# A change to a kernel

A Trainium2 kernel in raw Bass for eight cores. Each change is traced through the code before it is run; then its result is given, and at the end why.

## The inputs

From the reference program:

~~~python
kernel_name = 'mk_vit_tower_d1_tok_img256_r4_15c676'
~~~

The reference program's inputs, by name, type and shape, before any split over the cores:

~~~text
x: float32 [32, 64, 64, 64]
L0_tok_ln_q_w: float32 [64]
L0_tok_ln_q_b: float32 [64]
L0_tok_Wq: float32 [64, 64]
L0_tok_ln_kv_w: float32 [64]
L0_tok_ln_kv_b: float32 [64]
L0_tok_Wkv: float32 [128, 64]
L0_tok_proj_w: float32 [64, 64]
L0_tok_proj_b: float32 [64]
L0_attn_f_in_proj_w: float32 [256, 64]
L0_attn_f_in_proj_b: float32 [256]
L0_attn_f_x_proj_w: float32 [384, 128]
L0_attn_f_x_proj_b: float32 [384]
L0_attn_f_dt_bias: float32 [128]
L0_attn_f_A_log: float32 [128, 16]
L0_attn_f_D_skip: float32 [128]
L0_attn_f_out_proj_w: float32 [64, 128]
L0_attn_f_out_proj_b: float32 [64]
L0_attn_b_in_proj_w: float32 [256, 64]
L0_attn_b_in_proj_b: float32 [256]
L0_attn_b_x_proj_w: float32 [384, 128]
L0_attn_b_x_proj_b: float32 [384]
L0_attn_b_dt_bias: float32 [128]
L0_attn_b_A_log: float32 [128, 16]
L0_attn_b_D_skip: float32 [128]
L0_attn_b_out_proj_w: float32 [64, 128]
L0_attn_b_out_proj_b: float32 [64]
L0_attn_norm_w: float32 [64]
L0_attn_norm_b: float32 [64]
L0_attn_conv_w: float32 [64, 1, 3]
L0_attn_conv_b: float32 [64]
L0_ffn_gate_w: float32 [64, 16]
L0_ffn_gate_b: float32 [16]
L0_ffn_w1: float32 [16, 64, 128]
L0_ffn_w2: float32 [16, 64, 128]
L0_ffn_w3: float32 [16, 128, 64]
~~~

## The kernel

This version passes the check below. Parts that the changes do not touch are left out, as marked.

~~~python
from contextlib import contextmanager
import concourse.bass as bass
from concourse import mybir
F32 = mybir.dt.float32
F16 = mybir.dt.float16
BF16 = mybir.dt.bfloat16
ALU = mybir.AluOpType
ACT = mybir.ActivationFunctionType
AX = mybir.AxisListType
CORES = 8
BATCH, C, SIDE, STRIDE, HEADS = 32 // CORES, 64, 64, 4, 8
T = (SIDE // STRIDE) ** 2
N = STRIDE * STRIDE
PIX = N * T
HALVES = 2
STEPS = BATCH // HALVES
COLS = STEPS * T
DI, SN = 128, 16
SP = DI // HEADS
EXPERTS, HID = 16, 128
EPS = 1e-5
BANK = 512
CH = 2 * BANK
KCH = PIX // CH
RUNS = [("f", 0), ("f", 1), ("b", 0), ("b", 1)]
WIDE = HALVES * T
LANDINGS, DECAYS, STATES, HIDDENS = 8, 8, 16, 4
PAIRS = N // 2
PIECES = [(k, 2) for k in range(0, N - 2, 2)] + [(N - 2, 1), (N - 1, 1)]
PICKS = HALVES * T // 128
# ... lines 31 to 34 left out
    {"skip": 1, "out": 0, "centre": 1, "variance": 1, "gate": 2, "turn": 6},
]
ACT_AT = [
# ... lines 38 to 44 stand in the diff
    {"gated": 0, "scale": 1},
    {"gated": 0, "scale": 1},
    {"gated": 0, "add": 1, "scale": 2, "logits": 3, "second": 4, "tokens": 4, "weights": 5, "parts": 5},
]
POOL_AT = [
    {"dt": 2, "rest": 3, "low": 4},
# ... lines 51 to 55 left out
ACT_LAST = {"square": 3, "root": 6, "tokens": 8, "ratio": 12, "dispatch": 15}
DVE_LAST = {"gated": 1, "add": 3, "scale": 7, "logits": 9, "second": 10, "tokens": 12, "weights": 13, "parts": 14}
TQ = T // 4
PARTS = [("mean", 128), ("sum_c", 32), ("sum_d", 32), ("center", 128), ("ysel", 128), ("dup", 1),
# ... lines 60 to 70 left out
PACKED = _n
EARLY = AT["f_win"][0]
class Core:
    def __init__(self, nc):
        self.nc = nc
        self.sems = {}
        self.weights_in = nc.alloc_semaphore("weights_in")
        self.out_written = nc.alloc_semaphore("out_written")
        self.pack = nc.alloc_sbuf_tensor("pack", [128, PACKED], F32)
        self.bsel = nc.alloc_sbuf_tensor("bsel", [128, 4 * 128], F16)
# ... lines 81 to 83 left out
        self.wk = nc.alloc_sbuf_tensor("wk_folded", [128, 128], F32)
        self.wv = nc.alloc_sbuf_tensor("wv_folded", [128, 128], F32)
        self.cols = nc.alloc_sbuf_tensor("cols", [128, 16], F32)
        self.neg_a = nc.alloc_sbuf_tensor("neg_a", [128, 2 * SP], F32)
# ... lines 88 to 90 left out
        self.w_raw = nc.alloc_sbuf_tensor("w_raw", [128, 2 * EXPERTS * HID], F32)
# ... lines 92 to 97 left out
    def p(self, name, i=0, w=None):
        at, width = AT[name]
        return self.pack[:, at + i:at + i + (width if w is None else w)]
# ... lines 101 to 111 left out
    def take(self, words, dtype=F32):
        at, self.used = self.used, self.used + words
        assert self.used <= self.arena_words, self.used
        view = self.arena[:, at:at + words]
        return view if dtype == F32 else view.bitcast(dtype)
    def bank(self, b, n=1):
        return self.psum[:, b * BANK:(b + n) * BANK]
def attention_and_tower(core, xin, params, bsel, rsel, psel, weights, out):
    nc, p, S = core.nc, core.p, core.sem
    xt = [core.take(PIX) for _ in range(STEPS)]
    scaled = core.take(3 * 128)
    xsq = core.take(PIX)
    kq = core.take(PIX)
    mean_t = core.take(8 * T)
    v = [core.take(PIX) for _ in range(STEPS)]
# ... lines 127 to 133 stand in the diff
    top, den, rden = (core.take(TQ) for _ in range(3))
    slot = [core.bank(0, 2), core.bank(2, 2)]
# ... lines 136 to 142 stand in the diff
    q_bias, o_bias = core.cols[:, 0:1], core.cols[:, 2:3]
    def bcast_n(view, n):
# ... lines 145 to 158 stand in the diff
        @block.sync
        def _(sp):
# ... lines 161 to 168 stand in the diff
            sp.dma_start(core.rsel[:, :], rsel).then_inc(S("late_params_in"), 16)
            sp.dma_start(core.psel[:, :], psel).then_inc(S("late_params_in"), 16)
            for kept, source in zip((core.w_raw, core.sel, core.w3), weights):
                sp.dma_start(kept[:, :], source).then_inc(core.weights_in, 16)
            tower_sync(sp, core, t, tower_sem, out)
        @block.gpsimd
        def _(pool):
            def mean(s, par):
                for c in range(KCH):
                    pool.wait_ge(S(f"x_in{s}_{c}"), 16)
                pool.wait_ge(S("rf_sum"), s)
                x = xt[par]
                pool.tensor_tensor(mean_t, x[:, 0:8 * T], x[:, 8 * T:16 * T], ALU.add).then_inc(S("mean_part"), 1)
                for i, n in enumerate((4, 2)):
                    pool.wait_ge(S("mean_part"), 3 * s + i - 2)
                    pool.tensor_tensor(mean_t[:, 0:n * T], mean_t[:, 0:n * T], mean_t[:, n * T:2 * n * T], ALU.add)\
                        .then_inc(S("mean_part"), 1)
                pool.wait_ge(S("mean_part"), 3 * s)
# ... lines 187 to 207 stand in the diff
            def pre_x(s, c):
                if s > 0 and c == 0:
                    act.wait_ge(S("sum_x2"), s)
                act.wait_ge(S(f"x_in{s}_{c}"), 16)
                act.activation(xsq[:, chunk(c)], xt[s][:, chunk(c)], ACT.Square).then_inc(S("x_sq"), 1)
            def pre_rf(s):
                act.wait_ge(S("rf_sum"), s + 1)
                act.activation(rf_sq, rf, ACT.Square, scale=1.0 / N).then_inc(S("rf_sq"), 1)
            def base(s):
                act.wait_ge(S("bias_o"), 1)
                act.activation(core.h[:, bass.ds(s * T, T)], rf, ACT.Identity, bias=o_bias, scale=1.0 / N)\
                   .then_inc(S("h_base"), 1)
            def pre_q_square(s):
                act.wait_ge(S("q_stats"), s + 1)
                act.activation(q_musq, small[:, 0:T], ACT.Square, scale=1.0 / N).then_inc(S("q_musq"), 1)
            def pre_q_rstd(s):
                act.wait_ge(S("q_var"), s + 1)
                act.activation(q_rstd, q_rstd, ACT.Ln, bias=EPS).then_inc(S("q_ln"), 1)
                act.wait_ge(S("q_ln"), s + 1)
                act.activation(q_rstd, q_rstd, ACT.Exp, scale=-0.5).then_inc(S("q_rstd"), 1)
            def pre_x_square(s):
                act.wait_ge(S("sum_x"), s + 1)
                if s > 0:
                    act.wait_ge(S("x_var"), s)
                act.activation(musq, rows, ACT.Square).then_inc(S("x_musq"), 1)
            def pre_x_rstd(s, par):
                act.wait_ge(S("x_var"), s + 1)
# ... lines 235 to 290 stand in the diff
                dve.wait_ge(S("x_in0_0"), 16)
                for c in range(1, KCH):
                    dve.wait_ge(S(f"x_in0_{c}"), 16)
                    if c > 1:
                        dve.wait_ge(S("mean_first"), c - 1)
                    dve.tensor_tensor(mean_t[:, 0:CH], xt[0][:, chunk(0)] if c == 1 else mean_t[:, 0:CH],
                                      xt[0][:, chunk(c)], ALU.add).then_inc(S("mean_first"), 1)
                dve.wait_ge(S("mean_first"), KCH - 1)
# ... lines 299 to 305 left out
                dve.tensor_scalar(scaled[:, 128:256], p("wk"), p("lnkv_w"), None, ALU.mult)
                dve.tensor_scalar(scaled[:, 256:384], p("wv"), p("lnkv_w"), None, ALU.mult).then_inc(S("fold_scaled"), 1)
# ... lines 308 to 313 left out
                dve.tensor_scalar(core.cols[:, 0:1], fold_cols[:, 0:1], C ** -0.5, None, ALU.mult).then_inc(S("folded"), 1)
            def fold_out_bias():
                dve.wait_ge(S("bias_o_mm"), 1)
                dve.tensor_tensor(core.cols[:, 2:3], fold_cols[:, 2:3], p("proj_b"), ALU.add).then_inc(S("bias_o"), 1)
            def fold_late():
# ... lines 319 to 326 left out
                dve.tensor_scalar(p("b_win"), p("b_win"), p("norm_w"), None, ALU.mult)
                dve.wait_ge(S("a_exp"), 1)
                dve.tensor_scalar(core.neg_a[:, :], core.neg_a[:, :], -1.0, None, ALU.mult).then_inc(S("folded"), 1)
            def pre_q_var(s):
                dve.wait_ge(S("q_musq"), s + 1)
                dve.tensor_tensor(q_rstd, small[:, T:2 * T], q_musq, ALU.subtract).then_inc(S("q_var"), 1)
# ... lines 333 to 342 stand in the diff
                dve.tensor_tensor(rstd[par], rows, musq, ALU.subtract).then_inc(S("x_var"), 1)
            def weigh_k(s, c):
                dve.wait_ge(S("k_mm"), KCH * s + c + 1)
                if c == 0:
                    dve.wait_ge(S("q_out"), s + 1)
# ... lines 348 to 366 stand in the diff
                if i == 3 and s > 0:
                    dve.wait_ge(S("o_mm"), s)
                dve.tensor_tensor(av_sum if i == 3 else w[:, 0:n], w[:, 0:n], w[:, n:2 * n], ALU.add)\
                   .then_inc(S("av_sum" if i == 3 else "av_part"), 1)
            def halve_last(s, w):
                dve.wait_ge(S("av"), KCH * (s + 1))
                late = by_n(w)[:, :, T // 2:T]
                dve.tensor_tensor(late[:, 0:8], late[:, 0:8], late[:, 8:16], ALU.add).then_inc(S("av_part"), 1)
                dve.wait_ge(S("av_half"), 2)
            def finish(s):
                dve.wait_ge(S("o_mm"), s + 1)
# ... lines 378 to 446 stand in the diff
            def quarters(weights, source):
                for half in range(2):
                    for g in range(4):
                        view = by_n(source)[:, half * 8:half * 8 + 8, g * TQ:(g + 1) * TQ]
                        mm = pe.matmul(rows[32 * g:32 * g + 32, half * BANK:(half + 1) * BANK], weights, view,
                                       start=True, stop=True)
                return mm
            def fold():
# ... lines 455 to 458 left out
                pe.matmul(fold_cols[:, 0:1], p("wq"), p("lnq_b"), start=True, stop=True)
                pe.matmul(fold_cols[:, 1:2], p("wv"), p("lnkv_b"), start=True, stop=True).then_inc(S("fold_mm"), 1)
            def fold_out_bias():
                pe.wait_ge(S("folded"), 1)
# ... lines 463 to 469 stand in the diff
                    mm = pe.matmul(late_folds[:, C + i:C + i + 1], p("b_win", at, 128), p("norm_b"), start=True, stop=True)
                mm.then_inc(S("late_fold_mm"), 1)
            def pre_q(s):
# ... lines 473 to 485 stand in the diff
                    pe.wait_ge(S("s_scaled"), s)
                quarters(p("sum_c"), xt[par]).then_inc(S("sum_x"), 1)
            def pre_sum_squares(s):
                pe.wait_ge(S("x_sq"), KCH * (s + 1))
                pe.wait_ge(S("x_musq"), s + 1)
                quarters(p("sum_c"), xsq).then_inc(S("sum_x2"), 1)
            def project(weights, source, dst):
                for b in range(2):
# ... lines 494 to 584 stand in the diff
        take = core.take
        self.w_high, self.w_low = (take(EXPERTS * HID, F16) for _ in range(2))
        self.square = [take(T) for _ in range(2)]
        self.rstd = [take(T) for _ in range(2)]
        self.xi, self.zs, self.bm, self.cm = ([take(WIDE)] for _ in range(4))
        self.soft, self.dt, self.dx, self.rest = (take(WIDE) for _ in range(4))
        self.parts = [take(WIDE // 2, BF16) for _ in range(3)]
        self.rows = [take(4 * WIDE // 2, BF16)]
        self.landing = take(LANDINGS * WIDE)
        self.decay = take(DECAYS * WIDE)
# ... lines 595 to 601 left out
        self.tokens = [take(WIDE // 2, F16) for _ in range(2)]
        self.first, self.second = (take(PICKS * EXPERTS) for _ in range(2))
        self.top, self.pick, self.second_top, self.gap = (take(PICKS) for _ in range(4))
        self.dispatch_parts = take(PICKS * EXPERTS, F16)
        self.dispatch = [take(T // 2, F16) for _ in range(2)]
# ... lines 607 to 618 left out
    def norm_banks(self, i):
        if i in (0, 1, 5):
            bank = {0: self.y_bank[0], 1: self.high_bank, 5: self.y_bank[1]}[i]
# ... lines 622 to 625 left out
    def route_banks(self, j):
        bank = self.y_bank[j]
        return bank[:, 0:PICKS * EXPERTS], bank.bitcast(F16)[0:4 * EXPERTS, BANK:BANK + T]
    def route_tiles(self, j):
        w = PICKS * EXPERTS
        bank = self.y_bank[j]
        score, key, sent = (bank[:, w * i:w * (i + 1)] for i in (1, 2, 3))
        top, weight, ratio = (bank[:, 3 * T // 2 + PICKS * i:3 * T // 2 + PICKS * (i + 1)] for i in range(3))
# ... lines 634 to 637 left out
    at = n * WIDE % view.shape[-1]
# ... lines 639 to 641 left out
def tower_tensor(pe, core, t, S):
# ... lines 643 to 660 left out
        at, bank = {"xi": (0, t.low_bank), "z": (256, t.z_bank[r])}[name]
# ... lines 662 to 664 left out
    def project_xi(r, name):
        d, _ = RUNS[r]
        i, bank, freed = {"dtp": (0, t.low_bank, "xi"), "b": (1, t.b_bank[r], "z" if r else "xi"), "c": (2, t.low_bank, "dt_relu")}[name]
        pe.wait_ge(S(freed), r + 1)
        pe.matmul(bank, p(d + "_wx", 128 * i, 128), t.xi[r % 2], start=True, stop=True).then_inc(S(f"{name}_mm"), 1)
# ... lines 670 to 687 left out
    def skip(r):
        d, _ = RUNS[r]
# ... lines 690 to 719 left out
    def turn_dispatch(j):
        pe.wait_ge(S("dispatch_parts"), 2 * j + 2)
        for i in range(T // 128):
            mm = pe.transpose(t.route_banks(j)[1][:, 128 * i:128 * i + 128], t.dispatch_parts[:, 64 * i:64 * i + 64],
                              core.sel[:, 2 * EXPERTS * 128:])
        mm.then_inc(S("turned"), 1)
    def expert_in(j, e):
        n = EXPERTS * j + e
# ... lines 728 to 734 stand in the diff
            if n == 0 and which == 1:
                pe.wait_ge(S("scan"), SP * 4)
            if n >= 2:
                pe.wait_ge(S(used), n - 1)
            pe.matmul(bank[n % 2], t.w_high[:, at:at + HID], t.tokens[j], start=True, stop=False)
            pe.matmul(bank[n % 2], t.w_low[:, at:at + HID], t.tokens[j], start=False, stop=True).then_inc(S(name), 1)
        if e == 0:
            pe.wait_ge(S("dispatch"), j + 1)
# ... lines 743 to 756 left out
    def first(k):
        if k == 0:
            centre(0)
        if k == 1:
            variance(0)
        if k == 2:
            project_in(0, "xi")
        if k == 3:
            project_xi(0, "dtp")
    def rest():
        centre(1)
        project_xi(0, "b")
        project_xi(0, "c")
        variance(1)
        project_in(0, "z")
        project_in(1, "xi")
        project_in(1, "z")
        for r in range(4):
            at = PE_AT[r]
# ... lines 776 to 827 left out
def tower_chain(engine, t, S):
    def add_dt(r):
        engine.wait_ge(S("dt_ln"), r + 1)
        engine.wait_ge(S("dt_relu"), r + 1)
        engine.tensor_tensor(t.dt, t.dt, t.soft, ALU.add).then_inc(S("dt"), 1)
    def times_xi(r):
        engine.wait_ge(S("dt"), r + 1)
        engine.wait_ge(S("xi"), r + 1)
        if r >= 1:
            engine.wait_ge(S("dx_part"), 3 * r)
        engine.tensor_tensor(t.dx, t.dt, t.xi[r % 2], ALU.mult).then_inc(S("dx"), 1)
    def part_rest(r):
        engine.wait_ge(S("dx_part"), 3 * r + 1)
        engine.tensor_tensor(t.rest, t.dx, t.parts[0], ALU.subtract).then_inc(S("dx_rest"), 1)
    def part_low(r):
        engine.wait_ge(S("dx_part"), 3 * r + 2)
        engine.tensor_tensor(t.parts[2], t.rest, t.parts[1], ALU.subtract).then_inc(S("dx_part"), 1)
    return add_dt, times_xi, part_rest, part_low
def tower_scalar(act, core, t, S):
    p, x = core.p, core.x[:, :]
    def square(i):
        act.wait_ge(S("centred"), i + 1)
        if i >= 2:
            act.wait_ge(S("variance"), i - 1)
        bias = core.cols[:, 5:6] if i in (2, 3) else 0.0
        act.activation(t.square[i % 2], t.norm_banks(i)[0], ACT.Square, bias=bias).then_inc(S("squares"), 1)
    def inverse_root(i):
        act.wait_ge(S("variance"), i + 1)
        if i >= 2:
            act.wait_ge(S("x_ready"), i - 1)
        act.activation(t.rstd[i % 2], t.norm_banks(i)[1], ACT.Ln, bias=EPS).then_inc(S("rstd_ln"), 1)
        act.wait_ge(S("rstd_ln"), i + 1)
        act.activation(t.rstd[i % 2], t.rstd[i % 2], ACT.Exp, scale=-0.5).then_inc(S("rstd"), 1)
    def silu_xi(r):
        d, _ = RUNS[r]
# ... lines 863 to 869 left out
        d, _ = RUNS[r]
# ... lines 871 to 880 left out
        act.activation(t.soft, t.low_bank, ACT.Abs, bias=b_dt).then_inc(S("dt_abs"), 1)
# ... lines 882 to 884 left out
        act.activation(t.dt, t.low_bank, ACT.Relu, bias=b_dt).then_inc(S("dt_relu"), 1)
        act.wait_ge(S("dt_abs"), r + 1)
        act.activation(t.soft, t.soft, ACT.Exp, scale=-1.0).then_inc(S("dt_exp"), 1)
        act.wait_ge(S("dt_exp"), r + 1)
        act.activation(t.soft, t.soft, ACT.Ln, bias=1.0).then_inc(S("dt_ln"), 1)
    def plain(r, name, out, bank):
        d, _ = RUNS[r]
# ... lines 892 to 894 left out
        act.activation(out, bank, ACT.Identity, bias=p(f"{d}_b{name.upper()}")).then_inc(S(f"{name}_out"), 1)
    def part_high(r):
        act.wait_ge(S("dx"), r + 1)
        if r >= 1:
            act.wait_ge(S("dx_rows"), 48 * r)
            act.wait_ge(S("dx_mm"), SP * (r - 1) + 4)
        act.activation(t.parts[0], t.dx, ACT.Copy).then_inc(S("dx_part"), 1)
# ... lines 902 to 904 left out
    def decay(r, i):
        for k in (2 * i, 2 * i + 1):
# ... lines 907 to 914 left out
            act.activation(by_seq(wide(t.decay, n, 1))[:, :, 1:T], by_seq(wide(t.landing, n, 1))[:, :, 1:T], ACT.Exp,
                           scale=core.neg_a[:, at:at + 1]).then_inc(S("decay"), 1)
    def gelu():
        act.preload_act_table_set("gelu_and_others")
        act.wait_ge(S("conv"), 3)
        act.activation(t.conv, t.conv, ACT.Gelu, bias=p("conv_b")).then_inc(S("conv_gelu"), 1)
        act.preload_act_table_set("natural_log_exp_and_others")
    def tokens_high(j):
# ... lines 923 to 929 left out
    def ratio_exp(j):
        act.wait_ge(S("gap"), j + 1)
        act.activation(t.gap, t.gap, ACT.Exp).then_inc(S("ratio"), 1)
    def dispatch_out(j):
        act.wait_ge(S("turned"), j + 1)
        act.activation(t.dispatch[j][0:64, :], t.route_banks(j)[1], ACT.Copy).then_inc(S("dispatch"), 1)
    def silu_hidden(n):
        act.wait_ge(S("h1_mm"), n + 1)
        if n >= 2:
            act.wait_ge(S("h12"), n - 1)
        act.activation(t.act_h[n % 2], t.h1_bank[n % 2], ACT.Silu).then_inc(S("h1_act"), 1)
    def split(r):
        plain(r, "b", t.bm[r % 2], t.b_bank[r])
# ... lines 943 to 1002 stand in the diff
        n = SP * r + k
        pool.wait_ge(S("scan"), n + w)
        if k == 0:
            pool.wait_ge(S("c_out"), r + 1)
        part = wide(t.state, n, w).rearrange("p (k c) -> p k c", c=WIDE)
# ... lines 1008 to 1014 stand in the diff
        pool.tensor_tensor(core.h[:, :], core.h[:, :], t.conv, ALU.add).then_inc(S("conv_added"), 1)
    pool.wait_ge(core.sem("h_out"), 1)
    pool.memset(by_seq(t.decay)[:, :, 0:1], 0.0).then_inc(S("starts"), 1)
    for r in range(4):
        at = POOL_AT[r]
# ... lines 1020 to 1032 left out
def tower_vector(dve, core, t, S):
    add_dt, times_xi, part_rest, part_low = tower_chain(dve, t, S)
    p, x, h = core.p, core.x[:, :], core.h[:, :]
    def scale(i):
        dve.wait_ge(S("rstd"), i + 1)
        j = i % 2
        out, bias = half(x, j), 0.0
        if i in (2, 3):
            out, bias = half(x, j)[:, ::-1], core.cols[:, 5:6]
# ... lines 1042 to 1068 left out
        after, before = by_seq(t.conv)[:, :, 1:T], by_seq(t.conv)[:, :, 0:T - 1]
# ... lines 1070 to 1114 left out
    def pick_first(j):
        score, _, _, top, _, _ = t.route_tiles(j)
        pick_top(j, t.top, t.first)
        mark(dve.tensor_reduce(top, rows(score), AX.X, ALU.max))
    def pick_second(j):
        score, _, _, top, _, _ = t.route_tiles(j)
# ... lines 1121 to 1125 left out
    def weigh(j):
        _, _, sent, _, weight, ratio = t.route_tiles(j)
# ... lines 1128 to 1136 left out
    def split_dispatch(j):
# ... lines 1138 to 1144 left out
        parts = t.dispatch_parts.rearrange("p (t k u) -> p k t u", k=2, u=HALVES * EXPERTS)
# ... lines 1146 to 1148 left out
    def gate_hidden(n):
# ... lines 1150 to 1153 left out
        dve.tensor_tensor(t.hidden[n % HIDDENS], t.h2_bank[n % 2], t.act_h[n % 2], ALU.mult).then_inc(S("h12"), 1)
    def weigh_hidden(n):
        dve.wait_ge(S("d_mm"), n + 1)
        dve.wait_ge(S("h12"), n + 1)
        dve.tensor_tensor(t.hidden[n % HIDDENS], t.d_bank[n % 2], t.hidden[n % HIDDENS], ALU.mult).then_inc(S("hidden"), 1)
# ... lines 1159 to 1171 stand in the diff
            at = DVE_AT[r]
            for k in range(PAIRS):
                inject(r, k)
# ... lines 1175 to 1256 left out
    core = Core(nc)
# ... lines 1258 to 1274 left out
    mean = (same_half / 64).astype(f32)
# ... lines 1276 to 1278 left out
    sum_d = (i[:, None] // 8 == r[None] % 16).astype(f32)
    ysel = np.concatenate([(8 * j + i[:, None] % 8 == r[None]) for j in range(4)], 1).astype(f32)
    dup = -((i % 32) // 16).astype(f32).reshape(-1, 1)
    bsel = np.concatenate([(i[:, None] // 32 == g) & (i[:, None] % 16 == i[None] // 8) for g in range(4)], 1)
# ... lines 1283 to 1307 left out
        top, bottom = (lambda w: np.concatenate([w, zero])), (lambda w: np.concatenate([zero, w]))
        xp, xb = a["x_proj_w"], a["x_proj_b"]
        rows = np.concatenate([xd(xp[:DI]), nh(xp[DI:2 * DI]), nh(xp[2 * DI:])])
# ... lines 1311 to 1322 left out
    params = np.concatenate([pieces[name] for name, _ in PARTS], 1).astype(f32)
# ... lines 1324 to 1341 left out
~~~

## The check

Each version is built for the chip and then run in the instruction-level simulator with its race detector on. The run must end, and the outputs must be finite and agree with the reference within bounds. A version can fail by a data race, a semaphore race, a deadlock, NaN or inf, wrong values, a read of memory that it has not written, or a refusal by the build. The simulator fills memory that was never written with NaN and refuses most reads of bytes that still belong to an earlier tile.

## Change 1, to the kernel above

~~~diff
--- before.py
+++ after.py
@@ -38,7 +38,7 @@
     {"silu": 2, "softplus": 3, "parts": 5},
     {"square": 3, "root": 3, "silu": 3, "softplus": 4, "parts": 6},
     {"square": 3, "root": 3, "silu": 3, "softplus": 4, "parts": 6},
-    {"square": 4, "root": 4},
+    {"high_weights": (0, 1, 2, 3), "square": 4, "root": 4},
 ]
 DVE_AT = [
     {},
@@ -127,7 +127,7 @@
     rf, rf_sq, q_musq, q_rstd, q, av_sum = (core.take(T) for _ in range(6))
     musq = core.take(CH)
     rstd = [core.take(CH) for _ in range(2)]
-    prob = core.take(CH)
+    prob = [core.take(CH) for _ in range(STEPS)]
     gain = core.take(CH)
     hi = core.take(CH // 2, F16)
     prob16 = core.take(CH // 2, F16)
@@ -136,7 +136,7 @@
     rows = core.bank(4, 2)
     small = core.bank(6)
     qb = core.bank(7)
-    folds, fold_cols, late_folds = core.bank(2), core.bank(3), qb[:, T:]
+    folds, fold_cols, late_folds = core.bank(4), core.bank(5), qb[:, T:]
     core.used = 0
     t = Tower(core)
     tower_sem = lambda name: core.sem("tower_" + name)
@@ -145,14 +145,16 @@
         return view.unsqueeze(1).to_broadcast([128, n, view.shape[-1]])
     def by_n(view):
         return view.rearrange("p (n t) -> p n t", n=N)
-    def schedule(step):
-        for s in range(STEPS):
-            step(s, s % 2, front=True, back=s > 0, pre=s + 1 < STEPS)
-        step(STEPS, 0, front=False, back=True, pre=False)
-    def prob_slot(s, c):
-        return slot[(c + 1) % 2 if s == STEPS - 1 else 1]
-    def v_slot(s, c):
-        return slot[c % 2 if s == 0 else 0]
+    def uses(kind, s, *chunks):
+        return [(kind, s, c) for c in chunks]
+    slot_uses = (uses("v", 0, 0, 1, 2) + uses("k", 0, 0, 1, 2, 3) + uses("v", 0, 3) + uses("k", 1, 0, 1, 2, 3)
+                 + [use for c in range(KCH) for use in (("p", 0, c), ("v", 1, c))] + uses("p", 1, 0, 1, 2, 3))
+    slot_freed = {"v": "v_out", "k": "kq", "p": "av"}
+    def slot_of(kind, s, c):
+        return slot[slot_uses.index((kind, s, c)) % 2]
+    def slot_before(kind, s, c):
+        at = slot_uses.index((kind, s, c)) - 2
+        return None if at < 0 else (S(slot_freed[slot_uses[at][0]]), KCH * slot_uses[at][1] + slot_uses[at][2] + 1)
     def chunk(c):
         return slice(c * CH, (c + 1) * CH)
     with nc.Block() as block:
@@ -161,8 +163,8 @@
             def load_pixels(s):
                 for c in range(KCH):
                     sp.dma_start(xt[s][:, chunk(c)], xin[s][:, chunk(c)]).then_inc(S(f"x_in{s}_{c}"), 16)
+            sp.dma_start(core.pack[:, 0:EARLY], params[:, 0:EARLY]).then_inc(S("params_in"), 16)
             load_pixels(0)
-            sp.dma_start(core.pack[:, 0:EARLY], params[:, 0:EARLY]).then_inc(S("params_in"), 16)
             load_pixels(1)
             sp.dma_start(core.pack[:, EARLY:], params[:, EARLY:]).then_inc(S("late_params_in"), 16)
             sp.dma_start(core.bsel[:, :], bsel).then_inc(S("late_params_in"), 16)
@@ -187,21 +189,21 @@
                 pool.wait_ge(S("q_mm"), s)
                 pool.wait_ge(S("h_base"), s)
                 pool.tensor_tensor(rf, mean_t[:, 0:T], mean_t[:, T:2 * T], ALU.add).then_inc(S("rf_sum"), 1)
-            def step(s, par, front, back, pre):
-                if pre:
-                    mean(s + 1, 1 - par)
-                if front:
-                    pool.wait_ge(S("s_exp"), s + 1)
-                    pool.tensor_tensor(gain, prob, rstd[par], ALU.mult).then_inc(S("gain"), 1)
-                    pool.wait_ge(S("gain"), s + 1)
-                    pool.wait_ge(S("inv_den"), s + 1)
-                    pool.tensor_tensor(by_n(prob), by_n(gain), bcast_n(rden, N), ALU.mult).then_inc(S("prob"), 1)
-                if s == STEPS:
-                    for c in range(2):
-                        pool.wait_ge(S("av"), KCH * (s - 1) + c + 1)
-                        early = by_n(v[1 - par])[:, :, c * TQ:(c + 1) * TQ]
-                        pool.tensor_tensor(early[:, 0:8], early[:, 0:8], early[:, 8:16], ALU.add).then_inc(S("av_half"), 1)
-            schedule(step)
+            def weigh_prob(s):
+                pool.wait_ge(S("s_exp"), s + 1)
+                pool.tensor_tensor(gain, prob[s], rstd[s], ALU.mult).then_inc(S("gain"), 1)
+                pool.wait_ge(S("gain"), s + 1)
+                pool.wait_ge(S("inv_den"), s + 1)
+                pool.tensor_tensor(by_n(prob[s]), by_n(gain), bcast_n(rden, N), ALU.mult).then_inc(S("prob"), 1)
+            def halve_early(s, c):
+                pool.wait_ge(S("av"), KCH * s + c + 1)
+                early = by_n(v[s])[:, :, c * TQ:(c + 1) * TQ]
+                pool.tensor_tensor(early[:, 0:8], early[:, 0:8], early[:, 8:16], ALU.add).then_inc(S("av_half"), 1)
+            mean(1, 1)
+            weigh_prob(0)
+            weigh_prob(1)
+            halve_early(1, 0)
+            halve_early(1, 1)
             tower_gpsimd(pool, core, t, tower_sem)
         @block.scalar
         def _(act):
@@ -235,56 +237,63 @@
                 act.activation(rstd[par], rstd[par], ACT.Ln, bias=EPS).then_inc(S("x_ln"), 1)
                 act.wait_ge(S("x_ln"), s + 1)
                 act.activation(rstd[par], rstd[par], ACT.Exp, scale=-0.5).then_inc(S("x_rstd"), 1)
-            def v_out(s, par, c):
+            def v_out(s, c):
                 act.wait_ge(S("v_mm"), KCH * s + c + 1)
-                act.activation(v[par][:, c * CH:(c + 1) * CH], v_slot(s, c), ACT.Copy).then_inc(S("v_out"), 1)
-            def step(s, par, front, back, pre):
-                if front:
-                    v_out(s, par, 0)
-                if pre:
-                    pre_x(s + 1, 0)
-                if front:
-                    v_out(s, par, 1)
-                if pre:
-                    pre_rf(s + 1)
-                    pre_x(s + 1, 1)
-                if front:
-                    v_out(s, par, 2)
-                if pre:
-                    base(s + 1)
-                    pre_x(s + 1, 2)
-                if front and s == 0:
-                    v_out(s, par, 3)
-                if front:
-                    act.wait_ge(S("s_centred"), s + 1)
-                    act.activation(prob, prob, ACT.Exp).then_inc(S("s_exp"), 1)
-                if pre:
-                    pre_x(s + 1, 3)
-                    pre_q_square(s + 1)
-                    pre_q_rstd(s + 1)
-                if pre:
-                    pre_x_square(s + 1)
-                if front and s > 0:
-                    v_out(s, par, 3)
-                if front:
-                    act.wait_ge(S("prob"), s + 1)
-                    act.activation(hi, prob, ACT.Copy).then_inc(S("prob_hi"), 1)
-                if pre:
-                    pre_x_rstd(s + 1, 1 - par)
+                act.activation(v[s][:, c * CH:(c + 1) * CH], slot_of("v", s, c), ACT.Copy).then_inc(S("v_out"), 1)
+            def exp(s):
+                act.wait_ge(S("s_centred"), s + 1)
+                act.activation(prob[s], prob[s], ACT.Exp).then_inc(S("s_exp"), 1)
+            def prob_high(s):
+                act.wait_ge(S("prob"), s + 1)
+                if s > 0:
+                    act.wait_ge(S("prob16"), s)
+                act.activation(hi, prob[s], ACT.Copy).then_inc(S("prob_hi"), 1)
+            def bias_q(s):
+                act.wait_ge(S("q_scaled"), s + 1)
+                act.wait_ge(S("folded"), 1)
+                if s > 0:
+                    act.wait_ge(S("kq"), KCH * s)
+                act.activation(q, qb[:, 0:T], ACT.Identity, bias=q_bias).then_inc(S("q_out"), 1)
+            tower_first, tower_rest = tower_scalar(act, core, t, tower_sem)
             act.preload_act_table_set("natural_log_exp_and_others")
-            for c in range(KCH):
-                pre_x(0, c)
+            pre_x(0, 0)
+            pre_x(0, 1)
+            pre_x(0, 2)
+            v_out(0, 0)
+            pre_x(0, 3)
+            v_out(0, 1)
             pre_rf(0)
+            v_out(0, 2)
             pre_q_square(0)
             pre_q_rstd(0)
+            bias_q(0)
             pre_x_square(0)
-            pre_x_rstd(0, 0)
             base(0)
             act.wait_ge(S("late_params_in"), 64)
             act.activation(core.neg_a[:, 0:SP], p("f_alog"), ACT.Exp)
             act.activation(core.neg_a[:, SP:2 * SP], p("b_alog"), ACT.Exp).then_inc(S("a_exp"), 1)
-            schedule(step)
-            tower_scalar(act, core, t, tower_sem)
+            pre_x_rstd(0, 0)
+            pre_x(1, 0)
+            pre_rf(1)
+            base(1)
+            pre_x(1, 1)
+            pre_q_square(1)
+            pre_q_rstd(1)
+            bias_q(1)
+            pre_x(1, 2)
+            pre_x(1, 3)
+            exp(0)
+            pre_x_square(1)
+            v_out(0, 3)
+            prob_high(0)
+            pre_x_rstd(1, 1)
+            exp(1)
+            for c in range(KCH):
+                v_out(1, c)
+            tower_first(0)
+            prob_high(1)
+            tower_first(1)
+            tower_rest()
         @block.vector
         def _(dve):
             def mean_first():
@@ -333,10 +342,7 @@
             def pre_q(s):
                 dve.wait_ge(S("q_rstd"), s + 1)
                 dve.wait_ge(S("q_mm"), s + 1)
-                dve.tensor_tensor(q, qb[:, 0:T], q_rstd, ALU.mult).then_inc(S("q_scaled"), 1)
-                dve.wait_ge(S("q_scaled"), s + 1)
-                dve.wait_ge(S("folded"), 1)
-                dve.tensor_scalar(q, q, q_bias, None, ALU.add).then_inc(S("q_out"), 1)
+                dve.tensor_tensor(qb[:, 0:T], qb[:, 0:T], q_rstd, ALU.mult).then_inc(S("q_scaled"), 1)
             def pre_x(s, par):
                 dve.wait_ge(S("sum_x2"), s + 1)
                 dve.wait_ge(S("x_musq"), s + 1)
@@ -348,19 +354,19 @@
                     if s > 0:
                         dve.wait_ge(S("scores"), s)
                 dve.tensor_tensor(kq[:, c * CH:(c + 1) * CH].rearrange("p (n t) -> p n t", t=T),
-                                  slot[c % 2].rearrange("p (n t) -> p n t", t=T), bcast_n(q, CH // T), ALU.mult)\
+                                  slot_of("k", s, c).rearrange("p (n t) -> p n t", t=T), bcast_n(q, CH // T), ALU.mult)\
                    .then_inc(S("kq"), 1)
             def split_prob(s):
                 dve.wait_ge(S("prob_hi"), s + 1)
                 if s > 0:
                     dve.wait_ge(S("a_mm"), KCH * s)
-                dve.scalar_tensor_tensor(prob16, hi, p("dup"), prob, ALU.mult, ALU.add).then_inc(S("prob16"), 1)
-            def weigh_v(s, par, c):
+                dve.scalar_tensor_tensor(prob16, hi, p("dup"), prob[s], ALU.mult, ALU.add).then_inc(S("prob16"), 1)
+            def weigh_v(s, c):
                 dve.wait_ge(S("a_mm"), KCH * s + c + 1)
                 if c == 0:
                     dve.wait_ge(S("v_out"), KCH * (s + 1))
-                quarter = by_n(v[par])[:, :, c * TQ:(c + 1) * TQ]
-                dve.tensor_tensor(quarter, by_n(prob_slot(s, c)), quarter, ALU.mult).then_inc(S("av"), 1)
+                quarter = by_n(v[s])[:, :, c * TQ:(c + 1) * TQ]
+                dve.tensor_tensor(quarter, by_n(slot_of("p", s, c)), quarter, ALU.mult).then_inc(S("av"), 1)
             def halve_v(s, w, i):
                 dve.wait_ge(*((S("av"), KCH * (s + 1)) if i == 0 else (S("av_part"), 3 * s + i)))
                 n = 8 * T >> i
@@ -378,69 +384,64 @@
                 dve.wait_ge(S("h_base"), s + 1)
                 cols = core.h[:, bass.ds(s * T, T)]
                 dve.tensor_tensor(cols, qb[:, T:2 * T], cols, ALU.add).then_inc(S("h_out"), 1)
-            def step(s, par, front, back, pre):
-                if front:
-                    weigh_k(s, 0)
-                    weigh_k(s, 1)
-                    pre_x(s, par)
-                if s == STEPS:
-                    for i in range(1, 4):
-                        halve_v(s - 2, v[par], i)
-                if front:
-                    weigh_k(s, 2)
-                    weigh_k(s, 3)
-                if front and s > 0:
-                    fold_late()
-                if back:
-                    split_prob(s - 1)
-                if back:
-                    weigh_v(s - 1, 1 - par, 0)
-                if s == STEPS:
-                    finish(s - 2)
-                if front:
-                    dve.wait_ge(S("scores"), s + 1)
-                    dve.wait_ge(S("x_rstd"), s + 1)
-                    if back:
-                        dve.wait_ge(S("prob16"), s)
-                    dve.tensor_tensor(prob, rows, rstd[par], ALU.mult).then_inc(S("s_scaled"), 1)
-                    dve.wait_ge(S("s_scaled"), s + 1)
-                    dve.tensor_reduce(top, prob.rearrange("p (n t) -> p t n", n=N), AX.X, ALU.max)\
-                       .then_inc(S("s_max"), 1)
-                    dve.wait_ge(S("s_max"), s + 1)
-                    dve.tensor_tensor(by_n(prob), by_n(prob), bcast_n(top, N), ALU.subtract)\
-                       .then_inc(S("s_centred"), 1)
-                if back:
-                    weigh_v(s - 1, 1 - par, 1)
-                if back:
-                    weigh_v(s - 1, 1 - par, 2)
-                if pre:
-                    pre_q_var(s + 1)
-                if front:
-                    dve.wait_ge(S("s_exp"), s + 1)
-                    dve.tensor_reduce(den, prob.rearrange("p (n t) -> p t n", n=N), AX.X, ALU.add)\
-                       .then_inc(S("s_den"), 1)
-                    dve.wait_ge(S("s_den"), s + 1)
-                    dve.reciprocal(rden, den).then_inc(S("inv_den"), 1)
-                if back:
-                    weigh_v(s - 1, 1 - par, 3)
-                if pre:
-                    pre_q(s + 1)
-                if back and s < STEPS:
-                    halve_v(s - 1, v[1 - par], 0)
-                if s == STEPS:
-                    tower_first()
-                    halve_last(s - 1, v[1 - par])
-                    for i in range(1, 4):
-                        halve_v(s - 1, v[1 - par], i)
-                    finish(s - 1)
+            def centre_scores(s):
+                dve.wait_ge(S("scores"), s + 1)
+                dve.wait_ge(S("x_rstd"), s + 1)
+                dve.tensor_tensor(prob[s], rows, rstd[s], ALU.mult).then_inc(S("s_scaled"), 1)
+                dve.wait_ge(S("s_scaled"), s + 1)
+                dve.tensor_reduce(top, prob[s].rearrange("p (n t) -> p t n", n=N), AX.X, ALU.max).then_inc(S("s_max"), 1)
+                dve.wait_ge(S("s_max"), s + 1)
+                dve.tensor_tensor(by_n(prob[s]), by_n(prob[s]), bcast_n(top, N), ALU.subtract).then_inc(S("s_centred"), 1)
+            def sum_exp(s):
+                dve.wait_ge(S("s_exp"), s + 1)
+                dve.tensor_reduce(den, prob[s].rearrange("p (n t) -> p t n", n=N), AX.X, ALU.add).then_inc(S("s_den"), 1)
+                dve.wait_ge(S("s_den"), s + 1)
+                if s > 0:
+                    dve.wait_ge(S("prob"), s)
+                dve.reciprocal(rden, den).then_inc(S("inv_den"), 1)
             tower_first, tower_rest = tower_vector(dve, core, t, tower_sem)
-            mean_first()
             scale_weights()
             fold()
+            fold_out_bias()
+            mean_first()
             pre_q_var(0)
-            fold_out_bias()
             pre_q(0)
-            schedule(step)
+            weigh_k(0, 0)
+            weigh_k(0, 1)
+            pre_x(0, 0)
+            weigh_k(0, 2)
+            weigh_k(0, 3)
+            pre_q_var(1)
+            pre_q(1)
+            centre_scores(0)
+            weigh_k(1, 0)
+            weigh_k(1, 1)
+            sum_exp(0)
+            weigh_k(1, 2)
+            pre_x(1, 1)
+            weigh_k(1, 3)
+            fold_late()
+            split_prob(0)
+            centre_scores(1)
+            for c in range(KCH):
+                weigh_v(0, c)
+            for i in range(4):
+                halve_v(0, v[0], i)
+            finish(0)
+            sum_exp(1)
+            tower_first(0)
+            split_prob(1)
+            weigh_v(1, 0)
+            weigh_v(1, 1)
+            tower_first(1)
+            weigh_v(1, 2)
+            weigh_v(1, 3)
+            tower_first(2)
+            halve_last(1, v[1])
+            tower_first(3)
+            for i in range(1, 4):
+                halve_v(1, v[1], i)
+            finish(1)
             tower_rest()
         @block.tensor
         def _(pe):
@@ -463,7 +464,7 @@
                 pe.matmul(fold_cols[:, 2:3], p("proj"), core.cols[:, 1:2], start=True, stop=True).then_inc(S("bias_o_mm"), 1)
             def fold_late():
                 pe.wait_ge(S("late_params_in"), 64)
-                pe.wait_ge(S("q_scaled"), STEPS)
+                pe.wait_ge(S("q_out"), STEPS)
                 pe.matmul(late_folds[:, 0:C], p("f_wo")[0:C, :], p("center", 0, C)[0:C, :], start=True, stop=True)
                 pe.matmul(late_folds[:, C:C + 1], p("center"), p("f_bo"), start=True, stop=True)
                 for i, at in ((1, 0), (2, 256)):
@@ -473,13 +474,14 @@
                 pe.wait_ge(S("rf_sq"), s + 1)
                 if s > 0:
                     pe.wait_ge(S("q_var"), s)
-                    pe.wait_ge(S("q_scaled"), s)
+                    pe.wait_ge(S("q_out"), s)
                 pe.matmul(small[:, 0:T], p("mean"), rf, start=True, stop=True)
                 pe.matmul(small[:, T:2 * T], p("mean"), rf_sq, start=True, stop=True).then_inc(S("q_stats"), 1)
                 if s == 0:
                     pe.wait_ge(S("folded"), 1)
                 pe.matmul(qb[:, 0:T], core.wq[:, :], rf, start=True, stop=True).then_inc(S("q_mm"), 1)
             def pre_sum(s, par):
+                pe.wait_ge(S("bias_o"), 1)
                 for c in range(KCH):
                     pe.wait_ge(S(f"x_in{s}_{c}"), 16)
                 if s > 0:
@@ -494,91 +496,70 @@
                     mm = pe.matmul(dst[:, b * BANK:(b + 1) * BANK], weights, source[:, b * BANK:(b + 1) * BANK],
                                    start=True, stop=True)
                 return mm
-            def project_k(s, par, c):
-                if c == 0 and s > 0:
-                    pe.wait_ge(S("v_out"), KCH * s)
-                if c == 1 and s == 0:
-                    pe.wait_ge(S("bias_o"), 1)
-                if c == 1 and s > 0:
-                    pe.wait_ge(S("kq"), KCH * s)
-                if c >= 2:
-                    pe.wait_ge(S("kq"), KCH * s + c - 1)
-                project(core.wk[:, :], xt[par][:, c * CH:(c + 1) * CH], slot[c % 2]).then_inc(S("k_mm"), 1)
-            def project_v(s, par, c):
-                if s == 0 and c >= 2:
-                    pe.wait_ge(S("v_out"), c - 1)
-                elif s > 0 and c > 0:
-                    pe.wait_ge(S("v_out"), KCH * s + c)
-                else:
-                    pe.wait_ge(S("kq"), KCH * s + 3 + c)
-                project(core.wv[:, :], xt[par][:, c * CH:(c + 1) * CH], v_slot(s, c)).then_inc(S("v_mm"), 1)
+            def project_k(s, c):
+                if slot_before("k", s, c):
+                    pe.wait_ge(*slot_before("k", s, c))
+                project(core.wk[:, :], xt[s][:, chunk(c)], slot_of("k", s, c)).then_inc(S("k_mm"), 1)
+            def project_v(s, c):
+                if s == 0 and c == 0:
+                    pe.wait_ge(S("folded"), 1)
+                if s == 0:
+                    pe.wait_ge(S(f"x_in{s}_{c}"), 16)
+                if slot_before("v", s, c):
+                    pe.wait_ge(*slot_before("v", s, c))
+                project(core.wv[:, :], xt[s][:, chunk(c)], slot_of("v", s, c)).then_inc(S("v_mm"), 1)
             def spread_prob(s, c):
                 if c == 0:
                     pe.wait_ge(S("prob16"), s + 1)
-                    if s + 1 < STEPS:
-                        pe.wait_ge(S("kq"), KCH * (s + 2))
-                if s < STEPS - 1 and (c > 0 or s > 0):
-                    pe.wait_ge(S("av"), KCH * s + c)
-                elif s == STEPS - 1 and c == 1:
-                    pe.wait_ge(S("v_out"), KCH * STEPS)
-                elif s == STEPS - 1:
-                    pe.wait_ge(S("av"), KCH * s + max(0, c - 1))
-                project(core.bsel[:, c * 128:(c + 1) * 128], prob16, prob_slot(s, c)).then_inc(S("a_mm"), 1)
+                pe.wait_ge(*slot_before("p", s, c))
+                project(core.bsel[:, c * 128:(c + 1) * 128], prob16, slot_of("p", s, c)).then_inc(S("a_mm"), 1)
+            def sum_scores(s):
+                pe.wait_ge(S("kq"), KCH * (s + 1))
+                pe.wait_ge(S("x_var"), s + 1)
+                quarters(p("sum_d"), kq).then_inc(S("scores"), 1)
             def finish(s):
                 pe.wait_ge(S("av_sum"), s + 1)
                 pe.wait_ge(S("folded"), 2)
                 if s > 0:
                     pe.wait_ge(S("h_out"), s)
                 pe.matmul(qb[:, T:2 * T], p("proj"), av_sum, start=True, stop=True).then_inc(S("o_mm"), 1)
-            def step(s, par, front, back, pre):
-                if front:
-                    for c in range(KCH):
-                        project_k(s, par, c)
-                        if s == 0 and c == 1:
-                            pre_sum(0, 0)
-                        if c == (2 if s == 0 else 1):
-                            pre_sum_squares(s)
-                    if s > 0:
-                        fold_late()
-                    project_v(s, par, 0)
-                if front:
-                    pe.wait_ge(S("kq"), KCH * (s + 1))
-                    pe.wait_ge(S("x_var"), s + 1)
-                    quarters(p("sum_d"), kq).then_inc(S("scores"), 1)
-                if s == STEPS:
-                    finish(s - 2)
-                if back:
-                    spread_prob(s - 1, 0)
-                if front:
-                    project_v(s, par, 1)
-                if back:
-                    spread_prob(s - 1, 1)
-                if front:
-                    project_v(s, par, 2)
-                if s == 0:
-                    project_v(s, par, 3)
-                if back:
-                    spread_prob(s - 1, 2)
-                if pre:
-                    pre_q(s + 1)
-                if s == STEPS:
-                    tower_first(0)
-                if back:
-                    spread_prob(s - 1, 3)
-                if s == STEPS:
-                    tower_first(1)
-                    tower_first(2)
-                    tower_first(3)
-                    finish(s - 1)
-                if pre:
-                    pre_sum(s + 1, 1 - par)
-                if front and s > 0:
-                    project_v(s, par, 3)
             tower_first, tower_rest = tower_tensor(pe, core, t, tower_sem)
             fold()
+            project_v(0, 0)
+            fold_out_bias()
+            project_v(0, 1)
+            project_v(0, 2)
             pre_q(0)
-            fold_out_bias()
-            schedule(step)
+            pre_sum(0, 0)
+            project_k(0, 0)
+            project_k(0, 1)
+            pre_sum_squares(0)
+            project_k(0, 2)
+            project_k(0, 3)
+            project_v(0, 3)
+            sum_scores(0)
+            pre_q(1)
+            project_k(1, 0)
+            project_k(1, 1)
+            pre_sum(1, 1)
+            project_k(1, 2)
+            pre_sum_squares(1)
+            project_k(1, 3)
+            fold_late()
+            sum_scores(1)
+            for c in range(KCH):
+                spread_prob(0, c)
+                project_v(1, c)
+            finish(0)
+            tower_first(0)
+            tower_first(1)
+            tower_first(2)
+            spread_prob(1, 0)
+            spread_prob(1, 1)
+            tower_first(3)
+            spread_prob(1, 2)
+            spread_prob(1, 3)
+            finish(1)
             tower_rest()
 class Tower:
     def __init__(self, core):
@@ -728,7 +709,7 @@
         if e == 0:
             pe.wait_ge(S("tokens"), 3 * j + 3)
         if n == 0:
-            pe.wait_ge(S("w_split"), 1 + len(POOL_AT[3]["low_weights"]))
+            pe.wait_ge(S("w_split"), len(POOL_AT[3]["low_weights"]))
             pe.wait_ge(S("scan"), SP * 4 - 2)
         for which, bank, name, used in ((0, t.h1_bank, "h1_mm", "h1_act"), (1, t.h2_bank, "h2_mm", "h12")):
             at = (which * EXPERTS + e) * HID
@@ -943,60 +924,69 @@
         part_high(r)
         plain(r, "c", t.cm[r % 2], t.low_bank)
         part_middle(r)
-    act.wait_ge(core.weights_in, 48)
-    act.activation(t.w_high, core.w_raw[:, :], ACT.Copy).then_inc(S("w_split"), 1)
-    square(0)
-    inverse_root(0)
-    act.preload_act_table_set("silu_and_others")
-    silu_xi(0)
-    act.preload_act_table_set("natural_log_exp_and_others")
-    softplus(0)
-    square(1)
-    split(0)
-    inverse_root(1)
-    for r in range(4):
-        for k in range(PAIRS):
-            decay(r, k)
-            at = ACT_AT[r]
-            if k == at.get("square"):
-                square(r + 1)
-            if k == at.get("root"):
-                inverse_root(r + 1)
-            if k == at.get("silu"):
+    def high_weights(i, n):
+        cols = slice(i * 2 * EXPERTS * HID // n, (i + 1) * 2 * EXPERTS * HID // n)
+        act.wait_ge(core.weights_in, 48)
+        act.activation(t.w_high[:, cols], core.w_raw[:, cols], ACT.Copy).then_inc(S("w_high"), 1)
+    def first(k):
+        if k == 0:
+            square(0)
+            inverse_root(0)
+            act.preload_act_table_set("silu_and_others")
+            silu_xi(0)
+            act.preload_act_table_set("natural_log_exp_and_others")
+        if k == 1:
+            softplus(0)
+            split(0)
+            square(1)
+            inverse_root(1)
+    def rest():
+        for r in range(4):
+            for k in range(PAIRS):
+                decay(r, k)
+                at = ACT_AT[r]
+                if k == at.get("square"):
+                    square(r + 1)
+                if k == at.get("root"):
+                    inverse_root(r + 1)
+                if k == at.get("silu"):
+                    act.preload_act_table_set("silu_and_others")
+                    if r == 0:
+                        silu_z(0)
+                    silu_xi(r + 1)
+                    silu_z(r + 1)
+                    act.preload_act_table_set("natural_log_exp_and_others")
+                if k == at.get("softplus"):
+                    softplus(r + 1)
+                if k == at.get("parts"):
+                    split(r + 1)
+                if k in at.get("high_weights", ()):
+                    high_weights(k, len(at["high_weights"]))
+            if r == 0:
+                gelu()
+        tokens_high(0)
+        ratio_exp(0)
+        dispatch_out(0)
+        act.preload_act_table_set("silu_and_others")
+        for e in range(EXPERTS):
+            silu_hidden(e)
+            if e == ACT_LAST["square"]:
+                square(5)
+            if e == ACT_LAST["root"]:
+                act.preload_act_table_set("natural_log_exp_and_others")
+                inverse_root(5)
                 act.preload_act_table_set("silu_and_others")
-                if r == 0:
-                    silu_z(0)
-                silu_xi(r + 1)
-                silu_z(r + 1)
+            if e == ACT_LAST["tokens"]:
+                tokens_high(1)
+            if e == ACT_LAST["ratio"]:
                 act.preload_act_table_set("natural_log_exp_and_others")
-            if k == at.get("softplus"):
-                softplus(r + 1)
-            if k == at.get("parts"):
-                split(r + 1)
-        if r == 0:
-            gelu()
-    tokens_high(0)
-    ratio_exp(0)
-    dispatch_out(0)
-    act.preload_act_table_set("silu_and_others")
-    for e in range(EXPERTS):
-        silu_hidden(e)
-        if e == ACT_LAST["square"]:
-            square(5)
-        if e == ACT_LAST["root"]:
-            act.preload_act_table_set("natural_log_exp_and_others")
-            inverse_root(5)
-            act.preload_act_table_set("silu_and_others")
-        if e == ACT_LAST["tokens"]:
-            tokens_high(1)
-        if e == ACT_LAST["ratio"]:
-            act.preload_act_table_set("natural_log_exp_and_others")
-            ratio_exp(1)
-            act.preload_act_table_set("silu_and_others")
-        if e == ACT_LAST["dispatch"]:
-            dispatch_out(1)
-    for e in range(EXPERTS):
-        silu_hidden(EXPERTS + e)
+                ratio_exp(1)
+                act.preload_act_table_set("silu_and_others")
+            if e == ACT_LAST["dispatch"]:
+                dispatch_out(1)
+        for e in range(EXPERTS):
+            silu_hidden(EXPERTS + e)
+    return first, rest
 def tower_gpsimd(pool, core, t, S):
     add_dt, times_xi, part_rest, part_low = tower_chain(pool, t, S)
     def times_c(r, k, w):
@@ -1008,7 +998,7 @@
         pool.tensor_tensor(part, part, t.cm[r % 2].unsqueeze(1).to_broadcast([128, w, WIDE]), ALU.mult).then_inc(S("ch"), w)
     def low_weights(i, n):
         cols = slice(i * 2 * EXPERTS * HID // n, (i + 1) * 2 * EXPERTS * HID // n)
-        pool.wait_ge(S("w_split"), 1)
+        pool.wait_ge(S("w_high"), i + 1)
         pool.tensor_tensor(t.w_low[:, cols], core.w_raw[:, cols], t.w_high[:, cols], ALU.subtract).then_inc(S("w_split"), 1)
     def add_conv():
         pool.wait_ge(S("conv_gelu"), 1)
@@ -1159,13 +1149,17 @@
     def add_experts(j):
         dve.wait_ge(S("expert_mm"), EXPERTS * (j + 1))
         dve.tensor_tensor(half(h, j), t.y_bank[j][:, 0:T], half(h, j), ALU.add).then_inc(S("y_added"), 1)
-    def first():
-        scale(0)
+    def first(k):
+        if k == 0:
+            scale(0)
+        if k == 1:
+            add_dt(0)
+            times_xi(0)
+        if k == 2:
+            part_rest(0)
+        if k == 3:
+            part_low(0)
     def rest():
-        add_dt(0)
-        times_xi(0)
-        part_rest(0)
-        part_low(0)
         scale(1)
         convolve()
         for r in range(4):
~~~

### Trace

1. Hunks in diff order.
- `ACT_AT[3]` gains `"high_weights": (0, 1, 2, 3)`.
- `prob` becomes two SBUF tiles of CH words.
- `folds` and `fold_cols` move from banks 2 and 3 to 4 and 5, the banks of `rows`.
- `schedule`, `prob_slot` and `v_slot` give way to `slot_uses`, `slot_of` and `slot_before`, which cover `slot` (banks 0-1 and 2-3).
- Sync: early params load ahead of the pixels.
- Pool: `weigh_prob` and `halve_early`, as a flat list.
- Scalar: `v_out`, `exp`, `prob_high` and `bias_q` in a new flat order; `q_out` is now incremented here.
- Vector: `pre_q` multiplies in place in `qb`; `centre_scores` and `sum_exp`; flat order.
- Tensor: waits now on `q_out`, `bias_o`, `folded`, `x_in`; `sum_scores`; flat order.
- Tower: `w_split` threshold lowered, `w_high` semaphore added, `first(k)`/`rest` split on scalar and vector.

2. Sizes: T = 256, N = 16, PIX = 4096, CH = 1024, KCH = 4, STEPS = 2. Arena growth is 1024 words, 4 KiB per partition. `arena_words` and several `take` calls are left out, so no total can be formed.

3. Do the fold results collide with `rows`? PE writes banks 4 and 5 in `fold()`; DVE reads them and increments `folded`. `fold_out_bias` on PE waits `folded` 1 and writes `fold_cols[:, 2:3]`. DVE reads that and increments `bias_o`. The first write of `rows` is `pre_sum(0, 0)`, which now begins `pe.wait_ge(S("bias_o"), 1)`. That line closes it.

4. Is in-place `qb` legal and ordered? DVE takes one PSUM input (`qb`) and one SBUF input (`q_rstd`) and writes fp32, which the Trainium skill's PSUM page allows. ACT `bias_q(s)` waits `q_scaled` s+1 and `folded` 1, reads `qb`, and writes `q`. For s = 1 it waits `kq` 4, after the last read of the old `q`. `weigh_k(s, 0)` waits `q_out`. PE's next touch of bank 7 is `pre_q(1)` behind `q_out` 1, then `fold_late` behind `q_out` 2. Three engines take bank 7 in turn.

5. The slot table, by index: v00 v01 v02 = 0, 1, 2; k00..k03 = 3..6; v03 = 7; k10..k13 = 8..11; p00 v10 p01 v11 p02 v12 p03 v13 = 12..19; p10..p13 = 20..23. Parity gives the slot. Waits from `slot_before`, which looks two back:
- v02: `v_out` 1. k00: `v_out` 2. k01: `v_out` 3.
- k02: `kq` 1. k03: `kq` 2. v03 (slot 1, after k02): `kq` 3.
- k10 (slot 0, after k03): `kq` 4. k11 (slot 1, after v03): `v_out` 4.
- k12: `kq` 5. k13: `kq` 6. p00: `kq` 7. v10: `kq` 8.
- p01: `av` 1. v11: `v_out` 5. p03: `av` 3. v13: `v_out` 7.
- p10: `av` 4. p11: `v_out` 8. p12: `av` 5. p13: `av` 6.
Each threshold counts exactly the evacuation of the previous use, and each counter is raised by one engine in chunk order. Overwriting of a live slot is ruled out. Whether the queues can meet these waits is a separate question.

6. Opening of the queues. PE: `fold`, v00 (`folded` 1, `x_in0_0`), `fold_out_bias`, v01, v02 (`v_out` 1). ACT: three squares, `v_out(0, 0)`, a square, `v_out(0, 1)`, then `pre_rf(0)`, waiting for `rf_sum` 1. DVE reaches `mean_first` after `fold_out_bias`, whose `bias_o_mm` PE issues without needing `rf_sum`. So `rf_sum` 1 arrives, ACT does `v_out(0, 2)` (`v_out` = 3), and PE passes `pre_q(0)`. No cycle here.

7. Step 0 continues. PE `pre_sum(0, 0)` raises `sum_x` to 1. k00 needs `v_out` 2 and k01 needs `v_out` 3; both are met. ACT `pre_x_square(0)` has `sum_x` 1. `pre_sum_squares(0)` follows; DVE `weigh_k(0, 0)`, `weigh_k(0, 1)`, `pre_x(0, 0)`. PE k02, k03, then v03 with `kq` 3, then `sum_scores(0)` with `kq` 4 and `x_var` 1. ACT passes `base(0)`, the `neg_a` work and `pre_x_rstd(0, 0)`. `v_mm` is 4 but `v_out` is still 3.

8. Step 1 opening. Pool `mean(1, 1)` passes on `q_mm` 1 and `h_base` 1. ACT does `pre_x(1, 0)` with `sum_x2` 1, `pre_rf(1)`, `base(1)`. PE does `pre_q(1)`. DVE does `pre_q_var(1)`, `pre_q(1)`; ACT does `bias_q(1)` with `kq` 4, then `pre_x(1, 2)` and `pre_x(1, 3)`. DVE `centre_scores(0)` has `scores` 1 and `x_rstd` 1, so `exp(0)` runs. PE writes k10 with `kq` 4, and DVE raises `kq` to 5.

9. When does ACT evacuate v03? Its printed order after `exp(0)` is:
`pre_x_square(1)`
`v_out(0, 3)`
The first begins `act.wait_ge(S("sum_x"), s + 1)`, so `sum_x` 2. The only increment to 2 is in `quarters(p("sum_c"), xt[par]).then_inc(S("sum_x"), 1)` of `pre_sum(1, 1)`. PE's order is:
`project_k(1, 0)`
`project_k(1, 1)`
`pre_sum(1, 1)`
Before k11, PE executes `pe.wait_ge(*slot_before("k", 1, 1))`, which is `v_out` ≥ 4 by step 5. Only `v_out(0, 3)` supplies the fourth.

10. Can anything break that ring? ACT has issued `v_out` for chunks 0, 1 and 2 only, so the count is 3. A wait blocks its own queue, and PE's reordering covers LDWEIGHTS, not passing a semaphore wait of a later matmul. No other engine increments `v_out` or `sum_x` in the printed code. The index of ("k", 1, 1), rechecked: 3 + 4 + 1 = 8 entries precede k10, so k11 is 9, and entry 7 is ("v", 0, 3). The ring is PE k11 → `v_out` 4 → ACT behind `sum_x` 2 → PE behind k11. It holds for every timing.

11. The other engines then stop: DVE in `weigh_k(1, 1)` needs `k_mm` 6, with 5 reached; `sum_exp(0)` lies behind it, so Pool's `weigh_prob(0)` never gets `inv_den` 1. Nobody can release PE or ACT.

12. Remaining places, briefly. `prob_high(1)` waits `prob16` 1 before reusing `hi`; `sum_exp(1)` waits `prob` 1 before `rden`. `gain` on Pool is rewritten only after `s_exp` 2. Weight pieces: `low_weights(i)` waits `w_high` i+1, and the expert matmul waits `w_split` equal to the number of low pieces, each of which implies its high piece; the length of `POOL_AT[3]["low_weights"]` is left out. All but Pool's first `gain` write come after the stall.

13. Weighing: before the stall, steps 3 to 8 show ordered accesses and legal operands, with the arena total and some left-out lines unseen. The ring of step 9 is certain on every schedule. The forecast is a deadlock between the tensor and scalar queues, at `project_k(1, 1)` and `pre_x_square(1)`.

Verdict before the run: it deadlocks (chance of passing: 3 in 100).

### Result

The version deadlocked.

~~~text
DeadlockException: Deadlock detected!
simulate(): machine quiescent with 19 timeline(s) still parked — deadlock:
  Core 0: PE waits for ACT, ACT waits for PE.
  Core 0: PE is stuck at I-1624 (Matmult, kernel.py:496): v_out (Sem149) is 3 and must be >= 4. ACT I-390 (Activation, kernel.py:242) would add 1, but comes 2 instructions after I-387, where ACT is stuck; 4 more instructions would add to it.
  Core 0: ACT is stuck at I-387 (EventSemaphore, just before kernel.py:234): sum_x (Sem159) is 1 and must be >= 2. PE I-1639 (Matmult, kernel.py:452) would add 1, but comes 12 instructions after I-1624, wher
~~~

## Trying a fix

Step 9: PE's `Matmult` at I-1624 is `project_k(1, 1)` (`v_out` 3 of 4); ACT's I-387 is `pre_x_square(1)` (`sum_x` 1 of 2). `v_out(0, 3)` must go first. The same slip sits in `first(1)`: `split(0)` likely waits `b_mm` before `part_high(0)`.

~~~diff
--- before.py
+++ after.py
@@ -284,6 +284,6 @@
             pre_x(1, 3)
             exp(0)
+            v_out(0, 3)
             pre_x_square(1)
-            v_out(0, 3)
             prob_high(0)
             pre_x_rstd(1, 1)
@@ -938,5 +938,8 @@
         if k == 1:
             softplus(0)
-            split(0)
+            part_high(0)
+            part_middle(0)
+            plain(0, "b", t.bm[0], t.b_bank[0])
+            plain(0, "c", t.cm[0], t.low_bank)
             square(1)
             inverse_root(1)
~~~

`v_mm` 4 precedes `project_k(1, 1)`, so `v_out` reaches 4 and `sum_x` 2 follows. Later, DVE's `part_rest(0)` precedes its `finish(1)`, while PE issues `project_xi(0, "b")` after its own `finish(1)`. With both parts ahead of the `plain` copies, `dx_part` reaches 2 without PE's `rest()`. Here `dx` 1 and `dx_rest` 1 come from DVE alone. Left-out waits, the number of `low_weights` pieces and aliased tower banks remain the main risks. Chance of passing: 73 in 100.

The patched version passed the check.

The run confirms that the patched version drains both queues in the simulator; it was not run on a chip. The patch cures the fault and keeps the flat lists. It gives up the lead of `pre_x_square(1)` over `v_out(0, 3)`, and that of the "b" and "c" copies over the parts. The second hunk rests on the left-out wait in `plain` and was not run alone. `v_out(0, 3)` could also stand just before `exp(0)`.

## Why change 1 failed

The rule comes from the code: a wait holds what follows it on its queue. So the last evacuation that the slot table counts for a chunk must not stand behind work that PE gives only after that chunk.

In the earlier passing kernel ACT ran `v_out(s, par, 3)` for s == 0 ahead of the exponential and of `pre_x_square(s + 1)`.

A second ring likely lay behind the first; no run showed it. PE `finish(1)` needs `av_sum` 2, and DVE adds it only after `part_rest(0)` and `part_low(0)`, which need `dx_part` 1 and 2. ACT's `split(0)` put those behind the "b" and "c" copies, whose products PE issues in `rest()`. The same rule covers it: what `finish(1)` needs must not stand behind what PE issues after `finish(1)`. Before the change DVE ran `part_rest(0)` and `part_low(0)` in its own `rest()`, after its `finish(s - 1)`.

A chip would hang too: the hang page of the Trainium skill names unsatisfiable semaphore waits as a cause.

The trace in hindsight. The forecast was right, by the real cause. Steps 9 and 10 decided it, and they hold. Step 12 is incomplete: it surveys the "Remaining places, briefly" and misses the likely second ring through `part_rest`, `part_low` and `finish(1)`, which the patched version no longer has. Steps 2 and 12 rest partly on left-out lines, the arena total and the length of `low_weights`. The first run reached the simulator, so every `take` call had already passed its assertion on `arena_words`, which answers the arena doubt. That run stalled before the weight pieces mattered; the patched version ran to its end and passed, so the left-out length of `low_weights` fits the new waits.

To carry over. When queues are reordered, find for each wait the last increment that it counts, and check that nothing ahead of that increment on its queue waits, directly or through other queues, for work listed behind the first wait.
